# A change to a kernel

A Trainium2 kernel in raw Bass. Each change is traced through the code before it is run; then its result is given, and at the end why.

## The inputs

The reference program's inputs, by name, type and shape:

~~~text
x: float32 [4, 256, 128]
ctx_1024: float32 [4, 1601, 128]
L0_attn_Wq: float32 [128, 128]
L0_attn_Wk: float32 [128, 128]
L0_attn_Wv: float32 [128, 128]
L0_attn_Wb: float32 [4, 128]
L0_attn_conv_q: float32 [128, 4]
L0_attn_conv_k: float32 [128, 4]
L0_attn_conv_v: float32 [128, 4]
L0_attn_fir_s: float32 [4, 32, 3]
L0_attn_fir_m: float32 [4, 32, 15]
L0_attn_fir_l: float32 [4, 32, 63]
L0_attn_gate_w: float32 [4, 5, 128]
L0_attn_gate_b: float32 [4, 5]
L0_attn_log_temp: float32 [4, 1]
L0_attn_eps_param: float32 [4, 1]
L0_attn_norm_w: float32 [32]
L0_attn_Wo: float32 [128, 128]
L0_xattn_w_cq: float32 [128]
L0_xattn_b_cq: float32 []
L0_xattn_w_c: float32 [128]
L0_xattn_b_c: float32 []
L0_xattn_w_q: float32 [128]
L0_xattn_b_q: float32 []
L0_xattn_W_l: float32 [128, 512]
L0_xattn_b_l: float32 [128]
L0_ffn_gamma: float32 [128]
L0_ffn_beta: float32 [128]
L0_ffn_Wg: float32 [8, 128]
L0_ffn_bg: float32 [8]
L0_ffn_W1: float32 [8, 512, 128]
L0_ffn_b1: float32 [8, 512]
L0_ffn_W2: float32 [8, 128, 512]
L0_ffn_b2: float32 [8, 128]
L1_attn_w_qkv: float32 [128, 384]
L1_attn_b_qkv: float32 [384]
L1_attn_w_out: float32 [128, 128]
L1_attn_b_out: float32 [128]
L1_xattn_g_norm: float32 [128]
L1_xattn_null_kv: float32 [2, 64]
L1_xattn_Wq: float32 [128, 1024]
L1_xattn_Wkv: float32 [128, 2048]
L1_xattn_q_scale: float32 [64]
L1_xattn_k_scale: float32 [64]
L1_xattn_Wout: float32 [1024, 128]
L1_xattn_g_out: float32 [128]
L1_ffn_gate_w: float32 [128, 24]
L1_ffn_gate_b: float32 [24]
L1_ffn_w1: float32 [24, 128, 512]
L1_ffn_b1: float32 [24, 512]
L1_ffn_w2: float32 [24, 512, 128]
L1_ffn_b2: float32 [24, 128]
L2_attn_W_disp: float32 [128, 256]
L2_attn_W_val: float32 [128, 128]
L2_attn_rel_pos_emb: float32 [64, 16]
L2_attn_W_strain: float32 [16, 16]
L2_attn_W_pos: float32 [16, 16]
L2_attn_W_bond: float32 [16, 1]
L2_attn_W_dmg: float32 [16, 16]
L2_attn_b_dmg: float32 [16]
L2_attn_W_dmg_out: float32 [16, 1]
L2_attn_b_dmg_out: float32 [1]
L2_attn_W_cproj: float32 [128, 128]
L2_xattn_Wq: float32 [128, 128]
L2_xattn_bq: float32 [128]
L2_xattn_Wk: float32 [128, 128]
L2_xattn_bk: float32 [128]
L2_xattn_Wv: float32 [128, 128]
L2_xattn_bv: float32 [128]
L2_xattn_Wo: float32 [128, 128]
L2_xattn_bo: float32 [128]
L2_ffn_Wqkv: float32 [6, 128, 3072]
L2_ffn_q_scale: float32 [6, 64]
L2_ffn_k_scale: float32 [6, 64]
L2_ffn_Wo: float32 [6, 1024, 128]
L2_ffn_ln_g: float32 [6, 128]
L2_ffn_ln_b: float32 [6, 128]
L2_ffn_W1: float32 [6, 128, 682]
L2_ffn_b1: float32 [6, 682]
L2_ffn_W2: float32 [6, 341, 128]
L2_ffn_b2: float32 [6, 128]
L3_attn_Wr: float32 [128, 128]
L3_attn_Wk: float32 [128, 128]
L3_attn_Wv: float32 [128, 128]
L3_attn_Ww: float32 [128, 128]
L3_attn_Wo: float32 [128, 128]
L3_xattn_Wq1: float32 [16, 128, 8]
L3_xattn_bq1: float32 [16, 8]
L3_xattn_Wk1: float32 [16, 128, 8]
L3_xattn_bk1: float32 [16, 8]
L3_xattn_Wv1: float32 [16, 128, 8]
L3_xattn_bv1: float32 [16, 8]
L3_xattn_Wo1: float32 [128, 128]
L3_xattn_bo1: float32 [128]
L3_xattn_Wq2: float32 [16, 128, 8]
L3_xattn_bq2: float32 [16, 8]
L3_xattn_Wk2: float32 [16, 128, 8]
L3_xattn_bk2: float32 [16, 8]
L3_xattn_Wv2: float32 [16, 128, 8]
L3_xattn_bv2: float32 [16, 8]
L3_xattn_Wo2: float32 [128, 128]
L3_xattn_bo2: float32 [128]
L3_ffn_w_up: float32 [512, 128]
L3_ffn_w_down: float32 [128, 512]
~~~

## The kernel

This version passes the check below. Parts that the changes do not touch are left out, as marked.

~~~python
from contextlib import ExitStack
import numpy as np
import concourse.bass as bass
from concourse import mybir
F32 = mybir.dt.float32
U32 = mybir.dt.uint32
ALU = mybir.AluOpType
ACT = mybir.ActivationFunctionType
AX = mybir.AxisListType
P = 128
B = 4
T = 256
# ... lines 13 to 15 left out
S = 1601
BANK = 512
class Counter:
    def __init__(self, place, name, per=1, ahead=0):
        self.sem = place.semaphore(name)
        self.per, self.ahead = per, ahead
    def nth(self, n, it=0):
        return it * self.per + (n + self.ahead)
# ... lines 24 to 41 left out
    def counter(self, name, per=1, ahead=0):
        return Counter(self, name, per, ahead)
class Model:
    def __init__(self, nc, ctx, dram):
        place = Place(nc, ctx, "model")
        self.nc, self.dram = nc, dram
        self.X = place.sbuf("X", [P, NT, D])
# ... lines 49 to 52 left out
def load_model(m):
    nc = m.nc
    with ExitStack() as ctx:
        place = Place(nc, ctx, "load")
# ... lines 57 to 61 left out
        def _(sp):
            sp.dma_start(m.X[:, :, :], m.dram["x"].rearrange("b (u p) d -> p (b u) d", p=P)).then_inc(loaded.sem, 16)
# ... lines 64 to 77 left out
def post_norm(m, last=False):
    nc = m.nc
    with ExitStack() as ctx:
        place = Place(nc, ctx, "norm")
# ... lines 82 to 86 left out
        root_ready = place.counter("root_ready")
# ... lines 88 to 92 left out
        def _(dve):
# ... lines 94 to 102 left out
            dve.wait_ge(root_ready.sem, root_ready.nth(1))
            dve.reciprocal(rstd[:, :], rstd[:, :])
            dve.drain()
            for t in range(NT):
                dve.tensor_scalar(m.X[:, t, :], m.Y[:, t, :], mv[:, t, 0:1], rstd[:, t:t + 1],
                                  ALU.subtract, ALU.mult).then_inc(x_ready.sem, 1)
# ... lines 109 to 113 left out
        def _(act):
            act.wait_ge(var_ready.sem, var_ready.nth(1))
            act.activation(rstd[:, :], rstd[:, :], ACT.Sqrt).then_inc(root_ready.sem, 1)
# ... lines 117 to 132 left out
    def __init__(self, name, keys, heads, stride, dv, scale=1.0, context=False, biased=False, cosine=False, masked=False,
                 n_heads=16, choose=0, rotary=False, null=False, reach=None):
        self.name, self.keys, self.heads, self.stride, self.dv = name, keys, heads, stride, dv
        self.scale, self.context, self.biased, self.cosine, self.masked = scale, context, biased, cosine, masked
# ... lines 137 to 140 left out
def attention(m, a, xT, accT, neg_max_out=None, layer=0, add=False):
    nc = m.nc
    K = a.keys
# ... lines 144 to 220 left out
    before = list(prepare) + [("scores", U + i, None) for i in range(AHEAD)] + [("exp", U, None)]
    rounds = [(e, s) for s in range(-1 - early, 0) for e in (before if s == -1 else prepare)]
    after = [("invert", 0, None), ("turn_inverse", 0, None), ("skip", 0, None), ("final", 0, None)]
    with ExitStack() as ctx:
        place = Place(nc, ctx, "heads")
# ... lines 226 to 239 left out
        V = place.sbuf("V", [P, 2, KC, GC])
# ... lines 241 to 296 left out
        def _(sp):
# ... lines 298 to 305 left out
            def load(row, batch, k):
# ... lines 307 to 310 left out
                if a.biased:
                    sp.dma_start(bv[:, k, :], m.dram[a.name + "_bv"][bass.ds(row, 1), :]).then_inc(loaded[k].sem, 16)
# ... lines 313 to 490 left out
        def _(act):
# ... lines 492 to 502 left out
            def event(kind, u, j, s, b):
                k = (b + 1) % 2
                if (kind, u) in place_of and uses[place_of[kind, u]][2] == ACT_TAKES:
# ... lines 506 to 508 left out
                    elif kind == "project":
# ... lines 510 to 515 left out
                        else:
                            act.activation(KQ[:, k, c0:c], ps_p[:, 0:c - c0], ACT.Identity, bias=w[:, k, BK]).then_inc(taken[0].sem, 1)
# ... lines 518 to 527 left out
                elif kind == "root":
# ... lines 529 to 531 left out
                    act.activation(squares[:, c0:c1], squares[:, c0:c1], ACT.Ln, scale=NORM_RANGE)
                    act.drain()
                    act.activation(squares[:, c0:c1], squares[:, c0:c1], ACT.Exp, scale=-0.5).then_inc(rooted.sem, 1)
                elif kind == "exp":
# ... lines 536 to 541 left out
                    act.activation(probs[:, u % 2, lo:hi], v, ACT.Exp, bias=neg_max[:, u % 2:u % 2 + 1], scale=sign,
# ... lines 543 to 568 left out
        def _(dve):
# ... lines 570 to 585 left out
            def event(kind, u, j, s, b, g):
# ... lines 587 to 589 left out
                if isinstance(s, int) and s == -2 and kind not in starts:
# ... lines 591 to 593 left out
                    elif kind == "scale":
                        dve.drain().then_inc(scaled.sem, 1)
                elif kind == "project" and uses[place_of[kind, u]][2] == DVE_TAKES:
# ... lines 597 to 601 left out
                    else:
                        if c0 < real:
                            dve.tensor_scalar(KQ[:, k, c0:real], ps_p[:, 0:real - c0], w[:, k, BK], None, ALU.add)
                        dve.tensor_scalar(KQ[:, k, K:W], ps_p[:, K - c0:W - c0], w[:, k, BQ], sign * a.scale, ALU.add, ALU.mult)\
# ... lines 606 to 609 left out
                elif kind == "scale":
# ... lines 611 to 616 left out
                    if c1 == W:
                        dve.drain()
                        ins = dve.tensor_scalar(KQ[:, k, K:W], KQ[:, k, K:W], sign * a.scale * NORM_RANGE, None, ALU.mult)
# ... lines 620 to 625 left out
                elif kind == "scores":
# ... lines 627 to 631 left out
                    if a.masked:
                        dve.memset(least, 0.0)
                        dve.drain()
                        dve.tensor_tensor_reduce(out=masked[:, u % 2, lo:hi], in0=here, in1=mask[:, u % TB, lo:hi], scale=1.0,
# ... lines 636 to 638 left out
                    if not a.choose:
                        dve.tensor_reduce(least, here, AX.X, ALU.max, negate=True).then_inc(max_ready.sem, 1)
# ... lines 641 to 669 left out
                elif kind == "invert":
                    if not a.choose:
                        dve.wait_ge(probs_ready.sem, probs_ready.nth(0, s))
                    dve.reciprocal(inv[:, :], total[:, (b + 1) % 2, :])
# ... lines 674 to 700 left out
MASKED = -2.0 ** 100
TAKEN = -3.0e38
NORM_RANGE = float(2 ** 20)
def to_rows(m, accT, norm=None, bias=None):
    nc = m.nc
    with ExitStack() as ctx:
        place = Place(nc, ctx, "rows")
# ... lines 708 to 715 left out
        root_ready = place.counter("root_ready")
# ... lines 717 to 722 left out
        if norm is not None:
# ... lines 724 to 727 left out
            def _(act):
                act.wait_ge(var_ready.sem, var_ready.nth(1))
                act.activation(rstd[:, :], rstd[:, :], ACT.Sqrt).then_inc(root_ready.sem, 1)
        @block.vector
        def _(dve):
# ... lines 733 to 744 left out
            dve.wait_ge(root_ready.sem, root_ready.nth(1))
            dve.reciprocal(rstd[:, :], rstd[:, :])
            dve.wait_ge(gain_in.sem, gain_in.nth(16))
            dve.drain()
            for t in range(NT):
                dve.tensor_scalar(m.Y[:, t, :], m.Y[:, t, :], mv[:, t, 0:1], rstd[:, t:t + 1], ALU.subtract, ALU.mult)
# ... lines 751 to 753 left out
def add_column(m, accT, column):
    nc = m.nc
    with ExitStack() as ctx:
        place = Place(nc, ctx, "bias")
        bias = place.sbuf("bias", [P, 1])
# ... lines 759 to 761 left out
        def _(sp):
            sp.dma_start(bias[:, :], column.rearrange("(p o) -> p o", o=1)).then_inc(bias_in.sem, 16)
        @block.vector
        def _(dve):
            dve.wait_ge(bias_in.sem, bias_in.nth(16))
            dve.tensor_scalar(accT[:, :], accT[:, :], bias[:, 0:1], None, ALU.add)
CH = T // 32
def gated_delta(m):
    nc = m.nc
    with ExitStack() as outer:
        keep = Place(nc, outer, "delta")
        kT = keep.sbuf("kT", [P, CH, B, 32])
        kqT = keep.sbuf("kqT", [P, CH, 2, B, 32])
        vbT = keep.sbuf("vbT", [P, CH, B, 32])
        total = keep.sbuf("total", [P, CH, D])
        gates = keep.sbuf("gates", [P, CH, 4, 5])
        u = keep.sbuf("u", [P, CH, D])
        k = keep.sbuf("k", [P, CH, D])
        wT = keep.sbuf("wT", [P, CH, P])
        attnT = keep.sbuf("attnT", [P, CH, P])
        delta_project(m, kT, kqT, vbT, gates, total)
        delta_inverse(m, kT, kqT, vbT, u, k, wT, attnT)
        delta_scan(m, kqT, k, u, wT, attnT, gates, total)
FIR_PAD = 62
FIRS = ((0, 3), (1, 15), (5, 63))
FIR_SETS = 21
def delta_project(m, kT, kqT, vbT, gates, total):
    nc = m.nc
    H = 4
    Q, K, V, BETA = 0, 1, 2, 3
    with ExitStack() as ctx:
        place = Place(nc, ctx, "proj")
# ... lines 794 to 801 left out
        row = place.sbuf("row", [P, 60])
        small = place.sbuf("small", [P, 1])
        xpad = place.sbuf("xpad", [P, B, 3 + T])
        xc = place.sbuf("xc", [P, CH, B, 32])
        sig = place.sbuf("sig", [P, 4, B * T])
        sq = place.sbuf("sq", [P, 2, B * T])
        both = place.sbuf("both", [P, 2, B * T])
        vT = [place.sbuf(f"vT{i}", [P, B, FIR_PAD + T]) for i in range(4)]
        mid = place.sbuf("mid", [P, 15])
        middle = place.sbuf("middle", [P, B, T])
        vc = place.sbuf("vc", [P, CH, B, 32])
        fir = place.sbuf("fir", [P, 3, CH, B, 32])
        part = place.sbuf("part", [P, CH, D])
        stat = place.sbuf("stat", [P, CH, H])
        keep = place.sbuf("keep", [P, H])
        ps = [place.psum(f"ps{i}", [P, 4, BANK]) for i in range(2)]
        w_in = place.counter("w_in")
        small_in = place.counter("small_in")
        padded = place.counter("padded")
        cleared = place.counter("cleared")
        wt_ready = place.counter("wt_ready")
        made = place.counter("made")
        sig_ready = place.counter("sig_ready")
        taken = place.counter("taken")
# ... lines 826 to 831 stand in the diff
        xc_ready = place.counter("xc_ready")
        logits_made = place.counter("logits_made")
        logits_taken = place.counter("logits_taken")
        temp_ready = place.counter("temp_ready")
        shifted = place.counter("shifted")
        exp_ready = place.counter("exp_ready")
        fir_made = place.counter("fir_made")
        fir_taken = place.counter("fir_taken")
        middle_made = place.counter("middle_made")
        middle_ready = place.counter("middle_ready")
        rows_made = place.counter("rows_made")
        rows_taken = place.counter("rows_taken")
        block = ctx.enter_context(nc.Block())
        ORDER = (V, K, Q)
        at = {V: ps[0][:, 0:2, :], K: ps[0][:, 2:4, :], Q: ps[1][:, 0:2, :], BETA: ps[1][:, 2:4, :]}
        def cols(half):
            return slice(half * BANK, (half + 1) * BANK)
        def by_batch(v):
# ... lines 850 to 852 left out
        def by_chunk_of(v):
            return v.rearrange("p (b c i) -> p b c i", c=CH, i=32)
        @block.sync
        def _(sp):
            sp.dma_start(w[:, :, :], m.dram["L0_attn_proj"]).then_inc(w_in.sem, 16)
            sp.dma_start(conv[:, :, :, :].rearrange("p i j d -> p (i j d)"), m.dram["L0_attn_conv"].broadcast_to([P, 12 * D])).then_inc(w_in.sem, 16)
            sp.dma_start(coef[:, :], m.dram["L0_attn_coef"]).then_inc(small_in.sem, 16)
            sp.dma_start(mid[:, :], m.dram["L0_attn_fir_m"].rearrange("h d k -> (h d) k")).then_inc(small_in.sem, 16)
            sp.dma_start(ident32[:, :], m.dram["c_ident32"]).then_inc(small_in.sem, 16)
            sp.dma_start(same[:, :], m.dram["c_same_head32"]).then_inc(small_in.sem, 16)
            sp.dma_start(gate_w[:, :], m.dram["L0_attn_gate"]).then_inc(small_in.sem, 16)
            sp.dma_start(row[:, :], m.dram["L0_attn_row"].broadcast_to([P, 60])).then_inc(small_in.sem, 16)
            sp.wait_ge(cleared.sem, cleared.nth(1))
            sp.wait_ge(taken.sem, taken.nth(2))
            for i in range(1, 4):
                n = P - 32 * i
                sp.dma_start(vT[i][0:n, :, :], vT[0][32 * i:, :, :]).then_inc(moved.sem, 16)
                sp.dma_start(vT[i][n:, :, :], vT[0][0:32 * i, :, :]).then_inc(moved.sem, 16)
        @block.tensor
        def _(pe):
# ... lines 873 to 879 left out
            for half in range(2):
                pe.matmul(at[BETA][:, half, :], w[:, BETA, :], xpad[:, 2 * half:2 * half + 2, 3:], start=True, stop=True).then_inc(made.sem, 1)
            pe.wait_ge(small_in.sem, small_in.nth(96))
# ... lines 883 to 892 left out
            def filtered(f, half, sets):
                first, taps = FIRS[f]
                for s in sets:
                    for r in range(4):
# ... lines 897 to 899 left out
                        off = FIR_PAD - (taps - 1) + j
                        for q in range(4):
                            mm = pe.matmul(ps[half][32 * q:32 * q + 32, r, :], diag[32 * r:32 * r + 32, 4 * (first + s) + q, :],
                                           vT[(q - r) % 4][32 * r:32 * r + 32, 2 * half:2 * half + 2, off:off + T],
# ... lines 904 to 912 left out
            pe.wait_ge(root_ready.sem, root_ready.nth(1))
            filtered(0, 0, range(1)).then_inc(fir_made.sem, 1)
            pe.wait_ge(root_ready.sem, root_ready.nth(2))
            pe.wait_ge(sig_ready.sem, sig_ready.nth(8))
# ... lines 917 to 921 left out
            turned(ps[1][:, 0:2, :], vc)
            turned(ps[1][:, 2:4, :], fir[:, 0])
            filtered(2, 0, range(8, 16)).then_inc(fir_made.sem, 1)
            pe.wait_ge(rows_taken.sem, rows_taken.nth(2))
            filtered(2, 1, range(0, 8))
            pe.wait_ge(fir_taken.sem, fir_taken.nth(3))
            pe.wait_ge(middle_ready.sem, middle_ready.nth(1))
            turned(ps[0][:, 0:2, :], fir[:, 1])
            filtered(2, 1, range(8, 16)).then_inc(fir_made.sem, 1)
            pe.wait_ge(fir_taken.sem, fir_taken.nth(4))
            turned(ps[0][:, 2:4, :], fir[:, 2])
        @block.scalar
        def _(act):
            act.activation(xpad[:, :, 3:], by_batch(m.XT[:, :]), ACT.Copy).then_inc(padded.sem, 1)
            for n, i in enumerate(ORDER):
                for half in range(2):
                    act.wait_ge(made.sem, made.nth(2 * n + half + 1))
                    act.activation(sig[:, i, cols(half)], at[i][:, half, :], ACT.Sigmoid).then_inc(sig_ready.sem, 1)
# ... lines 940 to 948 stand in the diff
            act.activation(gates[:, :, :, :], gates[:, :, :, :], ACT.Exp).then_inc(exp_ready.sem, 1)
            act.wait_ge(middle_made.sem, middle_made.nth(1))
            act.activation(fir[:, 1].rearrange("p c b i -> p b c i"), middle[:, :, :].rearrange("p b (c i) -> p b c i", i=32), ACT.Copy)\
               .then_inc(middle_ready.sem, 1)
        @block.gpsimd
        def _(pool):
            pool.memset(small[:, :], 1e-6)
            pool.memset(xpad[:, :, 0:3], 0.0).then_inc(padded.sem, 1)
            pool.memset(vT[0][:, :, 0:FIR_PAD], 0.0).then_inc(cleared.sem, 1)
            pool.tensor_copy(xc[:, :, :, :].rearrange("p c b i -> p b c i"), by_chunk_of(m.XT[:, :])).then_inc(xc_ready.sem, 1)
            pool.wait_ge(small_in.sem, small_in.nth(96))
            N = FIR_SETS * 4
            pool.tensor_tensor(diag[:, :, :], ident32[:, :].rearrange("p (o c) -> p o c", o=1).broadcast_to([P, N, 32]),
                               coef[:, :].rearrange("p (n o) -> p n o", o=1).broadcast_to([P, N, 32]), ALU.mult).then_inc(diag_ready.sem, 1)
# ... lines 963 to 968 stand in the diff
                return v.rearrange("p t (h o) -> p (t h) o", o=1).broadcast_to([P, CH * H, n])
            dve.wait_ge(w_in.sem, w_in.nth(32))
            for i in ORDER:
                dve.tensor_tensor(wt[:, i, :, :], w[:, i:i + 1, :].broadcast_to([P, 4, D]), conv[:, i, :, :], ALU.mult).then_inc(wt_ready.sem, 1)
            for half in range(2):
                dve.wait_ge(sig_ready.sem, sig_ready.nth(half + 1))
                dve.tensor_tensor(vT[0][:, 2 * half:2 * half + 2, FIR_PAD:], by_batch(at[V][:, half, :]), by_batch(sig[:, V, cols(half)]), ALU.mult)\
                   .then_inc(taken.sem, 1)
            for n, i in ((0, K), (1, Q)):
                for half in range(2):
                    dve.wait_ge(sig_ready.sem, sig_ready.nth(2 * n + half + 3))
                    dve.tensor_tensor(both[:, n, cols(half)], at[i][:, half, :], sig[:, i, cols(half)], ALU.mult)
                    dve.drain()
                    dve.tensor_tensor(sq[:, n, cols(half)], both[:, n, cols(half)], both[:, n, cols(half)], ALU.mult).then_inc(sq_ready.sem, 1)
            flat = gates[:, :, :, :].rearrange("p t h g -> p (t h) g")
# ... lines 984 to 1001 stand in the diff
            for h in range(H):
                dve.tensor_scalar(gates[:, :, h, :], gates[:, :, h, :], row[:, 20 + h:21 + h], None, ALU.mult)
            dve.drain()
            dve.tensor_reduce(stat[:, :, :].rearrange("p t h -> p (t h)"), flat, AX.X, ALU.max)
            dve.drain()
            dve.tensor_tensor(flat, flat, over(stat[:, :, :], 5), ALU.subtract).then_inc(shifted.sem, 1)
            dve.tensor_scalar(row[:, 24:28], row[:, 24:28], 0.0, 0.2, ALU.max, ALU.min)
            dve.drain()
            dve.tensor_scalar(keep[:, :], row[:, 24:28], -5.0, 1.0, ALU.mult, ALU.add)
            dve.wait_ge(exp_ready.sem, exp_ready.nth(1))
            dve.tensor_reduce(stat[:, :, :].rearrange("p t h -> p (t h)"), flat, AX.X, ALU.add)
            dve.drain()
            dve.reciprocal(stat[:, :, :], stat[:, :, :])
            dve.drain()
            dve.tensor_tensor(flat, flat, over(stat[:, :, :], 5), ALU.mult)
            dve.drain()
            for h in range(H):
                dve.tensor_scalar(gates[:, :, h, :], gates[:, :, h, :], keep[:, h:h + 1], row[:, 24 + h:25 + h], ALU.mult, ALU.add)
            dve.drain()
            def collect(n):
                f, half = 2 * (n // 2), n % 2
                R = min(4, FIRS[f][1])
                dve.wait_ge(fir_made.sem, fir_made.nth(n + 1))
                dve.tensor_reduce(chunked(fir[:, f], half), ps[half][:, 0:R, :].rearrange("p r (b c i) -> p b c i r", c=CH, i=32), AX.X, ALU.add)\
                   .then_inc(fir_taken.sem, 1)
            def weighted(n, v, p):
                gate = gates[:, :, :, p:p + 1].rearrange("p t h o -> p (t h) o").broadcast_to([P, CH * H, 32])
                dve.wait_ge(rows_made.sem, rows_made.nth(n + 1))
                to = total if n == 0 else part
                dve.tensor_tensor(to[:, :, :].rearrange("p t (h d) -> p (t h) d", d=32), v.rearrange("p k (t d) -> p (k t) d", d=32), gate, ALU.mult)\
# ... lines 1032 to 1037 left out
            def tap(j):
                src = vT[0][:, :, FIR_PAD - (taps - 1) + j:FIR_PAD - (taps - 1) + j + T]
# ... lines 1040 to 1058 left out
def delta_inverse(m, kT, kqT, vbT, u, k, wT, attnT):
    nc = m.nc
    H = 4
    LEVELS = 5
    with ExitStack() as ctx:
        place = Place(nc, ctx, "tiles")
# ... lines 1065 to 1100 left out
        def _(pe):
            for i, (to, v) in enumerate(((ps[0][:, 0:2, :], kT[:, :, :, :]), (ps[1][:, 0:2, :], kqT[:, :, 0, :, :]), (ps[1][:, 2:4, :], vbT[:, :, :, :]))):
# ... lines 1103 to 1105 left out
            for g in range(2):
                pe.wait_ge(rows_taken.sem, rows_taken.nth(2 * g + 1))
                for n, c in enumerate(of(g)):
                    for h in range(H):
                        for b in range(B):
                            on, to = slice(32 * h, 32 * h + 32), slice(32 * b, 32 * b + 32)
                            pe.matmul(ps[g][to, h, 32 * n:32 * n + 32], kqT[on, c, 0, b, :], kT[on, c, b, :], start=True, stop=True,
                                      skip_group_check=True)
                            mm = pe.matmul(ps[g][to, h, P + 64 * n:P + 64 * n + 64], kT[on, c, b, :], kqT[on, c, :, b, :], start=True, stop=True,
# ... lines 1115 to 1197 left out
def delta_scan(m, kqT, k, u, wT, attnT, gates, total):
    nc = m.nc
    H = 4
    with ExitStack() as ctx:
        place = Place(nc, ctx, "scan")
# ... lines 1203 to 1205 left out
        stat = place.sbuf("stat", [P, CH, H])
        small = place.sbuf("small", [P, 1])
# ... lines 1208 to 1223 left out
        root_ready = place.counter("root_ready")
# ... lines 1225 to 1231 left out
        def over(v):
            return v.rearrange("p t (h o) -> p (t h) o", o=1).broadcast_to([P, CH * H, 32])
# ... lines 1234 to 1238 left out
        def _(pe):
            for c in range(CH):
                if c:
# ... lines 1242 to 1248 left out
                    for h in range(H):
                        for b in range(B):
                            on, to = slice(32 * h, 32 * h + 32), slice(32 * b, 32 * b + 32)
                            pe.matmul(ps_s[to, h, 32 + 32 * c:64 + 32 * c], kqT[on, c, 1, b, :], state[on, b, :], start=True, stop=True,
# ... lines 1253 to 1273 left out
            flat = oT[:, :, :, :].rearrange("p b c i -> p (b c i)")
            for t in range(NT):
                mm = pe.matmul(ps_s[:, t // 4, (t % 4) * P:(t % 4 + 1) * P], flat[:, t * P:(t + 1) * P], Wo[:, :], start=True, stop=True)
# ... lines 1277 to 1279 left out
        def _(act):
# ... lines 1281 to 1286 left out
            act.activation(stat[:, :, :], stat[:, :, :], ACT.Sqrt, bias=small[:, 0:1], scale=1.0 / 32).then_inc(root_ready.sem, 1)
# ... lines 1288 to 1295 left out
        def _(dve):
            dve.memset(small[:, :], 1e-5)
            for c in range(CH):
                if c:
                    dve.wait_ge(w_made.sem, w_made.nth(c))
                    here = u[:, c, :].rearrange("p (h d) -> p h d", d=32)
                    dve.tensor_tensor(here, here, ps_w[:, :, 0:32], ALU.subtract).then_inc(u_ready.sem, 1)
# ... lines 1303 to 1312 left out
            gate = gates[:, :, :, 3:4].rearrange("p t h o -> p (t h) o").broadcast_to([P, CH * H, 32])
# ... lines 1314 to 1317 left out
            dve.tensor_reduce(stat[:, :, :].rearrange("p t h -> p (t h)"), heads(squares[:, :, :]), AX.X, ALU.add).then_inc(mean_ready.sem, 1)
            dve.wait_ge(root_ready.sem, root_ready.nth(1))
            dve.reciprocal(stat[:, :, :], stat[:, :, :])
            dve.drain()
            dve.tensor_tensor(heads(delta[:, :, :]), heads(total[:, :, :]), over(stat[:, :, :]), ALU.mult).then_inc(normed.sem, 1)
# ... lines 1323 to 1328 left out
def bidaf(m):
    nc = m.nc
    with ExitStack() as outer:
        keep = Place(nc, outer, "bidaf")
        c2qT = keep.sbuf("c2qT", [P, B * T])
        neg_max = keep.sbuf("neg_max", [P, NT])
        attention(m, Heads("L0_xattn", S, 1, P, D, biased=True, context=True, n_heads=1), m.XT, c2qT, neg_max_out=neg_max)
        with ExitStack() as ctx:
# ... lines 1337 to 1339 left out
            bias = place.sbuf("bias", [P, 1])
# ... lines 1341 to 1343 left out
            row = place.sbuf("row", [1, B, T])
            stat = place.sbuf("stat", [1, B])
# ... lines 1346 to 1353 left out
            small_in = place.counter("small_in")
# ... lines 1355 to 1357 left out
            shifted = place.counter("shifted")
            exp_ready = place.counter("exp_ready")
# ... lines 1360 to 1365 left out
            def _(sp):
                for tile, source in [(w_c[:, :], m.dram["L0_xattn_w_c"].rearrange("(p o) -> p o", o=1)),
# ... lines 1368 to 1370 left out
                    sp.dma_start(tile, source).then_inc(small_in.sem, 16)
            @block.tensor
            def _(pe):
                pe.wait_ge(small_in.sem, small_in.nth(64))
# ... lines 1375 to 1395 left out
            def _(act):
                act.wait_ge(shifted.sem, shifted.nth(1))
                act.activation(row[:, :, :], row[:, :, :], ACT.Exp).then_inc(exp_ready.sem, 1)
            @block.vector
            def _(dve):
                dve.wait_ge(small_in.sem, small_in.nth(64))
# ... lines 1402 to 1404 left out
                dve.scalar_tensor_tensor(out=best[:, :], in0=ps_c[:, 0:NT], scalar=bias[:, 0:1], in1=neg_max[:, :],
                                         op0=ALU.add, op1=ALU.subtract).then_inc(best_ready.sem, 1)
# ... lines 1407 to 1414 left out
                ins.then_inc(shifted.sem, 1)
                dve.wait_ge(exp_ready.sem, exp_ready.nth(1))
# ... lines 1417 to 1436 left out
def moe(m, name, E, normed):
    nc = m.nc
    F = 512
    FC = F // P
# ... lines 1441 to 1447 left out
    with ExitStack() as ctx:
        place = Place(nc, ctx, "moe")
# ... lines 1450 to 1462 left out
        at = place.sbuf("at", [P, NT, 8], U32)
# ... lines 1464 to 1478 left out
        small_in = place.counter("small_in")
        var_ready = place.counter("var_ready")
        root_ready = place.counter("root_ready")
# ... lines 1482 to 1501 left out
        def _(sp):
            for tile, source in ([(affine[:, 0:1], m.dram[name + "_gamma"].rearrange("(p o) -> p o", o=1)),
# ... lines 1504 to 1508 left out
                sp.dma_start(tile, source).then_inc(small_in.sem, 16)
# ... lines 1510 to 1521 left out
        def _(dve):
            dve.sem_inc(gated.sem, gated.ahead)
            if normed:
# ... lines 1525 to 1531 left out
                dve.wait_ge(root_ready.sem, root_ready.nth(1))
                dve.reciprocal(rstd[:, :], rstd[:, :])
                dve.drain()
                for t in range(NT):
                    dve.tensor_scalar(xn[:, t, :], m.X[:, t, :], mv[:, t, 0:1], rstd[:, t:t + 1],
                                      ALU.subtract, ALU.mult).then_inc(xn_ready.sem, 1)
                dve.wait_ge(small_in.sem, small_in.nth(16 * 6))
# ... lines 1539 to 1574 left out
            else:
                dve.tensor_tensor(z[:, :], top[:, :, 1], top[:, :, 0], ALU.subtract).then_inc(exp_in.sem, 1)
# ... lines 1577 to 1583 left out
            dve.wait_ge(small_in.sem, small_in.nth(16 * (6 if normed else 4)))
# ... lines 1585 to 1610 left out
        def _(act):
            if normed:
                act.wait_ge(var_ready.sem, var_ready.nth(1))
                act.activation(rstd[:, :], rstd[:, :], ACT.Sqrt).then_inc(root_ready.sem, 1)
            act.wait_ge(exp_in.sem, exp_in.nth(1))
            v = scores[:, :, :] if normed else z[:, :]
            act.activation(v, v, ACT.Exp).then_inc(exp_out.sem, 1)
# ... lines 1618 to 1628 left out
        def _(pe):
# ... lines 1630 to 1637 left out
            pe.wait_ge(small_in.sem, small_in.nth(16 * (6 if normed else 4)))
# ... lines 1639 to 1687 left out
def narrow_attention(m, a, qsrc, result=None):
    nc = m.nc
    H, DH, G = 4, 8, 4
    K = a.keys
# ... lines 1692 to 1695 left out
    scale = DH ** -0.5
    pairs = [(c, min(c + 2, KC)) for c in range(0, KC, 2)]
    J = len(pairs)
# ... lines 1699 to 1781 left out
    with ExitStack() as ctx:
        place = Place(nc, ctx, "narrow")
# ... lines 1784 to 1792 left out
        V = place.sbuf("V", [P, 2, KC, 16, 32])
# ... lines 1794 to 2012 left out
        def _(act):
# ... lines 2014 to 2016 left out
            for e in plan:
# ... lines 2018 to 2030 left out
                elif kind == "turned":
# ... lines 2032 to 2043 left out
                    else:
                        bank = full_t(act, e)
                        act.activation(probsT[0:high, c % PROBS, h, 0:wide], bank[0:high, 0:wide], ACT.Exp).then_inc(t_taken_act.sem, 1)
# ... lines 2047 to 2052 left out
        def _(dve):
            dve.wait_ge(loaded.sem, loaded.nth(LOADS))
            dve.tensor_scalar(cols[:, 0:G // SETS], cols[:, 0:G // SETS], -scale, None, ALU.mult).then_inc(scaled.sem, 1)
            dve.wait_ge(cleared.sem, cleared.nth(1))
            for e in plan:
                kind, s, n = e
                b, g = s // G, s % G
                if kind == "value":
# ... lines 2061 to 2065 left out
                    bias = rows[0:high, 0:D].rearrange("p (o h v) -> p o h v", o=1, v=DH).broadcast_to([high, c1 - c0, 16, DH])
# ... lines 2067 to 2069 left out
                elif kind == "scores":
# ... lines 2071 to 2075 left out
                    if a.masked:
                        at = 0
                        for u in range(TB):
                            lo, hi = a.reach[u]
                            ins = dve.tensor_tensor_reduce(out=masked[:, (N * s + n) % 8, u, lo:hi], in0=bank[:, at:at + hi - lo], in1=mask[:, u, lo:hi],
                                                           scale=1.0, scalar=-MASKED, op0=ALU.add, op1=ALU.min,
# ... lines 2082 to 2086 left out
                    elif t is None:
                        wide = rest[1] - rest[0]
                        dve.tensor_reduce(part[:, s % 2, :, h, piece], bank[:, 0:TB * wide].rearrange("p (t k) -> p t k", k=wide),
                                          AX.X, ALU.min).then_inc(s_taken.sem, 1)
                    else:
                        dve.tensor_reduce(part[:, s % 2, t, h, piece:piece + 1], bank[:, :], AX.X, ALU.min).then_inc(s_taken.sem, 1)
                    if not a.masked and n == N - 1:
                        dve.drain()
                        dve.tensor_reduce(top[:, s % 2, :, :].rearrange("p t (h r) -> p t h r", r=32)[:, :, :, DH],
                                          part[:, s % 2, :, :, :], AX.X, ALU.min).then_inc(top_ready.sem, 1)
                elif kind == "lift":
                    bank = full_s(dve, e)
                    dve.tensor_tensor(Q2[:, s % RING, :], bank[:, 0:T], KQ_of(s)[:, K:], ALU.subtract).then_inc(s_taken.sem, 1)
                elif kind == "turned" and a.masked:
# ... lines 2101 to 2106 left out
                    flat = lambda v: v.rearrange("p c q -> p (c q)")[:, 0:wide]
# ... lines 2108 to 2134 left out
        place = Place(nc, ctx, "cosine")
# ... lines 2136 to 2139 left out
def wide_attention(m, xnT):
    nc = m.nc
    K = S + 1
# ... lines 2143 to 2201 left out
    with ExitStack() as ctx:
        place = Place(nc, ctx, "wide")
# ... lines 2204 to 2215 left out
        V = place.sbuf("V", [P, 2, KC, 256])
# ... lines 2217 to 2383 left out
        def _(act):
            act.preload_act_table_set("natural_log_exp_and_others")
            act.wait_ge(cleared.sem, cleared.nth(2))
            for e in plan:
# ... lines 2388 to 2406 left out
                elif kind == "root":
# ... lines 2408 to 2412 left out
                    act.activation(rn[:, :, :], ss[:, :, :], ACT.Exp, scale=-0.5).then_inc(rooted.sem, 1)
# ... lines 2414 to 2464 left out
        def _(dve):
# ... lines 2466 to 2469 left out
            for e in plan:
# ... lines 2471 to 2494 left out
                elif kind == "max1":
# ... lines 2496 to 2498 left out
                    dve.tensor_reduce(nm[:, n % 2, i, 0:1], ps_s[i][:, :], AX.X, ALU.max, negate=True).then_inc(max_ready[i].sem, 1)
# ... lines 2500 to 2534 left out
def norm_rows(m, gain_dram):
    nc = m.nc
    with ExitStack() as ctx:
        place = Place(nc, ctx, "rows")
# ... lines 2539 to 2544 left out
        root_ready = place.counter("root_ready")
# ... lines 2546 to 2550 left out
        def _(act):
            act.wait_ge(var_ready.sem, var_ready.nth(1))
            act.activation(rstd[:, :], rstd[:, :], ACT.Sqrt).then_inc(root_ready.sem, 1)
        @block.vector
        def _(dve):
# ... lines 2556 to 2562 left out
            dve.wait_ge(root_ready.sem, root_ready.nth(1))
# ... lines 2564 to 2571 left out
def normed_columns(m, xnT, gain_dram):
    nc = m.nc
    with ExitStack() as ctx:
        place = Place(nc, ctx, "normed")
# ... lines 2576 to 2583 left out
        root_ready = place.counter("root_ready")
# ... lines 2585 to 2591 left out
        def _(dve):
# ... lines 2593 to 2599 left out
            dve.wait_ge(root_ready.sem, root_ready.nth(1))
            dve.reciprocal(rstd[:, :], rstd[:, :])
            dve.drain()
            for t in range(NT):
                dve.tensor_scalar(xn[:, t, :], m.X[:, t, :], mv[:, t, 0:1], rstd[:, t:t + 1],
                                  ALU.subtract, ALU.mult).then_inc(xn_ready.sem, 1)
# ... lines 2606 to 2611 left out
        def _(act):
            act.wait_ge(var_ready.sem, var_ready.nth(1))
            act.activation(rstd[:, :], rstd[:, :], ACT.Sqrt).then_inc(root_ready.sem, 1)
# ... lines 2615 to 2621 left out
def peridynamic(m):
    nc = m.nc
    J = 64
    H = 16
# ... lines 2626 to 2631 left out
    with ExitStack() as outer:
        keep = Place(nc, outer, "peri")
# ... lines 2634 to 2645 left out
def peridynamic_project(m, moved, value, pos, b_dmg):
    nc = m.nc
    G, J, PAD = 2, 64, 63
    with ExitStack() as ctx:
        place = Place(nc, ctx, "project")
# ... lines 2651 to 2688 left out
        def _(dve):
            dve.memset(moved[:, :, :, :, 0:PAD], 0.0)
            dve.memset(value[:, :, 0:PAD], 0.0)
            for n, (what, i, half) in enumerate(jobs):
# ... lines 2693 to 2695 left out
                both = ps[:, n % 2, :].rearrange("p (b t) -> p b t", b=2)
# ... lines 2697 to 2705 left out
def peridynamic_bonds(m, moved, pos, b_dmg, logits, damage):
    nc = m.nc
    G, J, PAD, JB = 2, 64, 63, 16
# ... lines 2709 to 2726 left out
    with ExitStack() as ctx:
        place = Place(nc, ctx, "bonds")
# ... lines 2729 to 2744 left out
        def sides(i):
            g, jb, p, c = units[i]
            j, t0 = jb * JB + 4 * c + p, first(jb)
            both = moved[:, g, :, :, :].rearrange("p b k t -> p k b t")
# ... lines 2749 to 2764 left out
        def _(dve):
            for kind, i in plan:
                if kind == "unit" and not by_pool(i):
# ... lines 2768 to 2770 left out
                    dve.tensor_tensor(out, window, here, ALU.subtract).then_inc(strain_dve.sem, 1)
# ... lines 2772 to 2828 left out
def peridynamic_softmax(m, logits, damage):
    nc = m.nc
    J, H = 64, 16
    with ExitStack() as ctx:
        place = Place(nc, ctx, "weights")
        mask = place.sbuf("mask", [P, J])
        b_out = place.sbuf("b_out", [P, 1])
        stat = place.sbuf("stat", [P, NT, H])
        small_in = place.counter("small_in")
        damage_ready = place.counter("damage_ready")
        shifted = place.counter("shifted")
# ... lines 2840 to 2842 left out
        def _(sp):
            sp.dma_start(mask[:, :], m.dram["L2_attn_mask"]).then_inc(small_in.sem, 16)
            sp.dma_start(b_out[:, :], m.dram["L2_attn_b_dmg_out"].rearrange("(o d) -> o d", o=1).broadcast_to([P, 1]))\
              .then_inc(small_in.sem, 16)
        @block.scalar
        def _(act):
            act.wait_ge(small_in.sem, small_in.nth(32))
# ... lines 2850 to 2852 left out
            for t in range(NT):
                act.wait_ge(shifted.sem, shifted.nth(t + 1))
                act.activation(logits[:, t, :, :], logits[:, t, :, :], ACT.Exp).then_inc(exp_l.sem, 1)
        @block.vector
        def _(dve):
            dve.wait_ge(small_in.sem, small_in.nth(32))
            for t in range(NT):
# ... lines 2860 to 2869 left out
                over = stat[:, t:t + 1, :].broadcast_to([P, J, H])
                dve.tensor_tensor(logits[:, t, :, :], logits[:, t, :, :], over, ALU.subtract).then_inc(shifted.sem, 1)
            for t in range(NT):
# ... lines 2873 to 2877 left out
                over = stat[:, t:t + 1, :].broadcast_to([P, J, H])
                dve.tensor_tensor(logits[:, t, :, :], logits[:, t, :, :], over, ALU.mult)
def peridynamic_gather(m, weights, value):
    nc = m.nc
    J, H, JB = 64, 16, 8
    NB = J // JB
    RING = 4
    with ExitStack() as ctx:
        place = Place(nc, ctx, "gather")
# ... lines 2887 to 2894 left out
        small_in = place.counter("small_in")
# ... lines 2896 to 2912 left out
        def _(sp):
            sp.dma_start(spread[:, :, :], m.dram["L2_attn_spread2"]).then_inc(small_in.sem, 16)
            sp.dma_start(ident4[:, :], m.dram["L2_attn_ident4"]).then_inc(small_in.sem, 16)
            for c in range(4):
                sp.dma_start(Wc[32 * c:32 * c + 32, :, :], m.dram["L2_attn_W_cproj"].rearrange("(r p) d -> p r d", p=32))\
                  .then_inc(small_in.sem, 16)
        @block.tensor
        def _(pe):
# ... lines 2921 to 2927 left out
            pe.wait_ge(small_in.sem, small_in.nth(16 * 6))
            pe.wait_ge(wT_ready.sem, wT_ready.nth(NTURN))
            def spread_out(n):
# ... lines 2931 to 2936 left out
                for r in range(2):
                    row = slice(64 * q + 32 * r, 64 * q + 32 * r + 32)
# ... lines 2939 to 2942 left out
            def add(n):
# ... lines 2944 to 2948 left out
                for s in range(2):
                    c = 2 * (n % 2) + s
                    for r in range(4):
                        row = slice(32 * r, 32 * r + 32)
# ... lines 2953 to 3004 left out
        place = Place(m.nc, ctx, "topk")
# ... lines 3006 to 3010 left out
def local_transformer(m):
    nc = m.nc
    with ExitStack() as ctx:
        place = Place(nc, ctx, "local")
        Z = place.sbuf("Z", [P, B * T])
        shifted = place.sbuf("shifted", [P, B * T])
# ... lines 3017 to 3040 left out
        place = Place(m.nc, ctx, "begin")
# ... lines 3042 to 3056 left out
def window_attention(m, Z, xs, KT, factors, mask, weights):
    nc = m.nc
    H, DH, PAIRS = 16, 64, 8
# ... lines 3060 to 3070 left out
    with ExitStack() as ctx:
        place = Place(nc, ctx, "window")
# ... lines 3073 to 3095 left out
        root_ready = place.counter("root_ready")
# ... lines 3097 to 3172 left out
        def _(act):
            act.preload_act_table_set("natural_log_exp_and_others")
            act.activation(xs[0:D // 2, :, WIN:], Z[0:D // 2, :].rearrange("p (b t) -> p b t", t=T), ACT.Copy).then_inc(xs_ready.sem, 1)
            for e in plan:
# ... lines 3177 to 3181 left out
                elif kind == "root":
# ... lines 3183 to 3185 left out
                    act.activation(ss[:, n % 2, :, :], ss[:, n % 2, :, :], ACT.Exp, scale=-0.5).then_inc(root_ready.sem, 1)
# ... lines 3187 to 3207 left out
        def _(pool):
            for e in plan:
# ... lines 3210 to 3214 left out
                elif kind in ("root", "rest"):
                    i = int(kind == "root")
                    if i:
                        pool.drain()
                        pool.wait_ge(root_ready.sem, root_ready.nth(n + 1))
# ... lines 3220 to 3222 left out
                elif kind == "s":
                    pool.wait_ge(masked_ready.sem, masked_ready.nth(n + 1))
                    v = masked[:, n % 2, :, :, :].rearrange("p h a d -> p (h a) d")
                    over = top[:, n % 2, :, :].rearrange("p h (a o) -> p (h a) o", o=1).broadcast_to([P, H, DH])
                    pool.tensor_tensor(v, v, over, ALU.subtract).then_inc(lowered.sem, 1)
        @block.vector
        def _(dve):
# ... lines 3230 to 3235 left out
            for e in plan:
# ... lines 3237 to 3253 left out
                elif kind == "s":
                    slot = full(dve, e)
                    both = masked[:, n % 2, :, :, :].rearrange("p h a d -> p (h a) d")
# ... lines 3257 to 3260 left out
                    dve.tensor_reduce(top[:, n % 2, :, :].rearrange("p h a -> p (h a)"), both, AX.X, ALU.max).then_inc(masked_ready.sem, 1)
# ... lines 3262 to 3278 left out
def gated_ffn(m, Z, xs, layer, weights):
    nc = m.nc
    FC = 3
# ... lines 3282 to 3284 left out
    with ExitStack() as ctx:
        place = Place(nc, ctx, "gated")
# ... lines 3287 to 3303 left out
        root_ready = place.counter("root_ready")
# ... lines 3305 to 3319 left out
        def _(dve):
# ... lines 3321 to 3335 left out
            for half in range(2):
                dve.wait_ge(root_ready.sem, root_ready.nth(half + 1))
# ... lines 3338 to 3357 left out
        def _(act):
            act.activation(xs[0:D // 2, :], Z[0:D // 2, :], ACT.Copy).then_inc(xs_ready.sem, 1)
            for half in range(2):
                act.wait_ge(var_taken.sem, var_taken.nth(half + 1))
                act.activation(work[:, halves[half]], work[:, halves[half]], ACT.Sqrt).then_inc(root_ready.sem, 1)
# ... lines 3363 to 3395 left out
def linear_recurrence(m):
    nc = m.nc
    HALVES = B * T // BANK
    with ExitStack() as ctx:
        place = Place(nc, ctx, "recur")
# ... lines 3401 to 3403 left out
        kT = place.sbuf("kT", [P, B * T])
        vT = place.sbuf("vT", [P, B * T])
# ... lines 3406 to 3421 left out
        root_ready = place.counter("root_ready")
# ... lines 3423 to 3450 left out
        def _(act):
# ... lines 3452 to 3458 left out
            act.activation(ms[:, :], ms[:, :], ACT.Sqrt).then_inc(root_ready.sem, 1)
        @block.vector
        def _(dve):
# ... lines 3462 to 3478 left out
            dve.wait_ge(root_ready.sem, root_ready.nth(1))
# ... lines 3480 to 3486 left out
        place = Place(m.nc, ctx, "double")
# ... lines 3488 to 3490 left out
def ternary_ffn(m):
    nc = m.nc
    F = 512
    FC = F // P
    with ExitStack() as ctx:
        place = Place(nc, ctx, "ternary")
        w = place.sbuf("w", [P, 2, FC * P])
        wq = place.sbuf("wq", [P, 2, FC * P])
        small = place.sbuf("small", [P, FC * P])
# ... lines 3500 to 3517 left out
        root_ready = place.counter("root_ready")
# ... lines 3519 to 3535 left out
        def _(dve):
            dve.tensor_tensor(sq[:, :, :], m.X[:, :, :], m.X[:, :, :], ALU.mult)
            dve.drain()
            dve.tensor_reduce(rms[:, :], sq[:, :, :], AX.X, ALU.add).then_inc(square_ready.sem, 1)
# ... lines 3540 to 3633 left out
def attention_layout(wq, wk, wv, wo, heads, bq=None, bk=None, bv=None, q_scale=None, k_scale=None):
# ... lines 3635 to 3644 left out
    both = np.concatenate([side(wq), side(wk), values] + columns, axis=2)
# ... lines 3646 to 3666 left out
def attention_inputs(x):
# ... lines 3668 to 3671 left out
    bias = x["L1_attn_b_qkv"].reshape(3, 16, 8)
# ... lines 3673 to 3751 left out
def constants():
# ... lines 3753 to 3757 left out
    scale = base[None, :] ** ((np.arange(T) - T // 2) / 16)[:, None]
    freqs, scale = np.tile(freqs, (1, 2)).astype(np.float64), np.tile(scale, (1, 2))
# ... lines 3760 to 3805 left out
~~~

## The check

Each version is built for the chip and then run in the instruction-level simulator with its race detector on. The run must end, and the outputs must be finite and agree with the reference within bounds. A version can fail by a data race, a semaphore race, a deadlock, NaN or inf, wrong values, a read of memory that it has not written, or a refusal by the build. The simulator fills memory that was never written with NaN and refuses most reads of bytes that still belong to an earlier tile. The race detector takes semaphore waits and drains, with what follows from them, as order. Queue order serves between TensorE's matmuls and transposes, except in the row-tile case below; on another engine it does not order a compute instruction's write after an earlier compute instruction's read, whatever the distance. It also counts as data races, when nothing orders them, two engines on one PSUM bank and 32-partition quadrant, reads included; two matmuls from different row tiles of one tiling mode into one bank and quadrant; and two Pool instructions in which different Q7 cores both read or both write the same 16 partitions, the cores being counted from each operand's start partition. A wait on an engine's compute instruction covers its earlier compute instructions. Most reads of SBUF or PSUM bytes last written under another tensor's name are refused, padding included.

## Change 1, to the kernel above

~~~diff
--- before.py
+++ after.py
@@ -826,6 +826,7 @@
         sq_ready = place.counter("sq_ready")
         sums_made = place.counter("sums_made")
         root_ready = place.counter("root_ready")
+        k_ready = place.counter("k_ready")
         diag_ready = place.counter("diag_ready")
         moved = place.counter("moved")
         vc_ready = place.counter("vc_ready")
@@ -940,9 +941,12 @@
             for half in range(2):
                 act.wait_ge(made.sem, made.nth(7 + half))
                 act.activation(sig[:, BETA, cols(half)], at[BETA][:, half, :], ACT.Sigmoid).then_inc(sig_ready.sem, 1)
+            act.preload_act_table_set("natural_log_exp_and_others")
             for n, i in ((0, K), (1, Q)):
                 act.wait_ge(sums_made.sem, sums_made.nth(n + 1))
-                act.activation(sig[:, i, :], at[i].rearrange("p h c -> p (h c)"), ACT.Sqrt, bias=small[:, 0:1]).then_inc(root_ready.sem, 1)
+                act.activation(sig[:, i, :], at[i].rearrange("p h c -> p (h c)"), ACT.Ln, bias=small[:, 0:1])
+                act.drain()
+                act.activation(sig[:, i, :], sig[:, i, :], ACT.Exp, scale=-0.5).then_inc(root_ready.sem, 1)
             act.wait_ge(small_in.sem, small_in.nth(96))
             act.activation(row[:, 20:24], row[:, 20:24], ACT.Exp, scale=-1.0).then_inc(temp_ready.sem, 1)
             act.wait_ge(shifted.sem, shifted.nth(1))
@@ -963,6 +967,12 @@
             pool.wait_ge(taken.sem, taken.nth(2))
             pool.tensor_copy(vc[:, :, :, :].rearrange("p c b i -> p b c i"),
                              vT[0][:, :, FIR_PAD:].rearrange("p b (c i) -> p b c i", i=32)).then_inc(vc_ready.sem, 1)
+            pool.wait_ge(sig_ready.sem, sig_ready.nth(8))
+            pool.tensor_tensor(vbT[:, :, :, :].rearrange("p c b i -> p b c i"),
+                               vT[0][:, :, FIR_PAD:].rearrange("p b (c i) -> p b c i", i=32), by_chunk_of(sig[:, BETA, :]), ALU.mult)
+            pool.wait_ge(k_ready.sem, k_ready.nth(1))
+            pool.tensor_tensor(kqT[:, :, 0, :, :].rearrange("p c b i -> p b c i"), kT[:, :, :, :].rearrange("p c b i -> p b c i"),
+                               by_chunk_of(sig[:, BETA, :]), ALU.mult)
         @block.vector
         def _(dve):
             def over(v, n):
@@ -984,18 +994,11 @@
             dve.wait_ge(logits_made.sem, logits_made.nth(1))
             dve.tensor_tensor(gates[:, :, :, :].rearrange("p t h g -> p t (h g)"), ps[0][:, 0, 0:160].rearrange("p (t g) -> p t g", g=20),
                               row[:, 0:20].rearrange("p (o h) -> p o h", o=1).broadcast_to([P, CH, 20]), ALU.add).then_inc(logits_taken.sem, 1)
-            dve.wait_ge(sig_ready.sem, sig_ready.nth(8))
-            dve.tensor_tensor(vbT[:, :, :, :].rearrange("p c b i -> p b c i"),
-                              vT[0][:, :, FIR_PAD:].rearrange("p b (c i) -> p b c i", i=32), by_chunk_of(sig[:, BETA, :]), ALU.mult)
             for n, i in ((0, K), (1, Q)):
                 dve.wait_ge(root_ready.sem, root_ready.nth(n + 1))
-                dve.reciprocal(sig[:, i, :], sig[:, i, :])
-                dve.drain()
                 if i == K:
-                    dve.tensor_tensor(kT[:, :, :, :].rearrange("p c b i -> p b c i"), by_chunk_of(both[:, n, :]), by_chunk_of(sig[:, i, :]), ALU.mult)
-                    dve.drain()
-                    dve.tensor_tensor(kqT[:, :, 0, :, :].rearrange("p c b i -> p b c i"), kT[:, :, :, :].rearrange("p c b i -> p b c i"),
-                                      by_chunk_of(sig[:, BETA, :]), ALU.mult)
+                    dve.tensor_tensor(kT[:, :, :, :].rearrange("p c b i -> p b c i"), by_chunk_of(both[:, n, :]), by_chunk_of(sig[:, i, :]), ALU.mult)\
+                       .then_inc(k_ready.sem, 1)
                 else:
                     dve.tensor_tensor(kqT[:, :, 1, :, :].rearrange("p c b i -> p b c i"), by_chunk_of(both[:, n, :]), by_chunk_of(sig[:, i, :]), ALU.mult)
             dve.wait_ge(temp_ready.sem, temp_ready.nth(1))
~~~

### Trace

1. Hunks in order.
 - `k_ready` is a new counter.
 - ACT: a table preload after the BETA sigmoids. Sqrt becomes Ln, drain, Exp(scale -0.5) on `sig[:, i, :]`, and `root_ready` moves to the Exp.
 - Pool: gains the products `vbT` (waits `sig_ready` 8) and `kqT[:, :, 0]` (waits `k_ready` 1).
 - DVE: loses the `sig_ready` 8 wait, the `vbT` product, two reciprocals with one drain each, the drain after `kT`, and the `kqT[:, :, 0]` product. `kT` now increments `k_ready`.

2. ACT, n=0, K. After `sums_made` 1, Ln reads `at[K]` = ps[0] banks 2 and 3, adds `small` = 1e-6 and writes `sig[:, K, :]`. Was anyone still reading `sig[:, K, :]`? DVE read it for `both`, drained, then squared with `sq_ready`. The sums are named for those squares, but their matmul lines are left out. The printed passing Sqrt wrote the same bytes at the same point, so the first write has not moved. The in-place Exp follows `act.drain()`, which closes Ln's write before Exp's read and rewrite. n=1 does the same with ps[1] banks 0 and 1.

3. Is PSUM released too early? PE waits `root_ready` 1 before `filtered(0, 0, ...)` writes ps[0] banks 0 to 3. The increment sits on the Exp, behind the drain that completes Ln's bank read, so the release is later than before, never earlier. Counts stay at 1 and 2, as DVE and PE expect.

4. Value: exp(-0.5·ln(s + 1e-6)) is 1/sqrt(s + 1e-6), which was Sqrt then reciprocal. For s=0, ln(1e-6) ≈ -13.8 and the Exp gives 1000, finite. For s=1 the result is 1. The Trainium skill's page "ScalarE: Activation LUTs" puts exp and ln both in the named set, and copy in every set, so the later Exp and Copy calls fit too. The sigmoids precede the preload. Exp's measured error of at most 165 ULP near its tested range is about 2e-5 relative, which is small for a norm factor.

5. Pool, `vbT`. Inputs are `vT[0]` from column 62 and `sig[:, BETA, :]`; all are SBUF, in an fp32 multiply with the same shape [P, 4, 8, 32], legal for Pool. `vT[0]` was written by DVE under `taken`, and Pool has waited for 2. `sig_ready` reaches 6 with V, K, Q and 8 with the two BETA halves, so waiting for 8 covers both. Does ACT rewrite BETA? Its later writes name only i = K and Q. The shifting DMAs only read `vT[0]`.

6. Pool, `kqT[:, :, 0]`. `kT` is written by DVE with `.then_inc(k_ready.sem, 1)`, one increment, awaited as 1. DVE writes `kqT[:, :, 1]` meanwhile. Per chunk, index 0 covers 128 elements and index 1 the next 128, so they are disjoint. Both products start at partition 0, so each Q7 core keeps its own 16 partitions. All DVE needs before `k_ready` is `root_ready` 1 and `logits_made`. Pool has by then already issued `xc_ready`, `diag_ready` and `vc_ready`, so no cycle is visible.

7. The removed `sig_ready` 8 wait on DVE: what else leaned on it? PE has its own `pe.wait_ge(sig_ready.sem, sig_ready.nth(8))` before the ps[1] work, and DVE's `collect` of those banks waits for `fir_made`. The printed DVE lines read BETA nowhere else. Lines 1032 to 1037 and 1040 to 1058 are left out, and nothing is concluded from them.

8. The removed drains on DVE. The queue now reads:
 - `tensor_tensor(gates..., ps[0]..., row..., ALU.add).then_inc(logits_taken.sem, 1)`
 - wait `root_ready` 1, then the `kT` product
 - wait `root_ready` 2, then the `kqT[:, :, 1]` product
 - wait `temp_ready` 1
 - `dve.tensor_scalar(gates[:, :, h, :], gates[:, :, h, :], row[:, 20 + h:21 + h], ...)` for h = 0 to 3.

 Line numbers confirm that the `for h` loop follows the `temp_ready` wait directly, since the diff covers 984 to 1001 and the loop is at 1002. Which drain orders the gates add before the h=0 read of `gates`? Formerly it was either reciprocal's drain or the one after `kT`. Now there is none. The first drain left comes after the h loop.

9. Could a semaphore chain replace it? `root_ready` 1 and 2 come from ACT after `sums_made` 1 and 2, and `temp_ready` comes from ACT after `small_in`. ACT waits for nothing from the gates add here. That add's own signal is `logits_taken`. If PE waits for it before issuing the Q sums, then `sums_made` 2, `root_ready` 2 and the loop would follow. PE lines 883 to 892 and 904 to 912 are left out, so that place is unseen. The printed need for `logits_taken` is `filtered(0, 0, ...)`, which overwrites ps[0] bank 0 and comes after the `root_ready` 1 wait. A wait serving it need not stand before the sums. DVE's squares for K and Q both precede the add, so the sums do not need it either.

10. Does DVE's queue serve instead? "VectorE: DVE Perf Modes" says that the drain shown after each op does not make a same-engine read after write safe, and asks for a semaphore; its measurement also found that one intervening op removed staleness. Two products intervene here, so silicon may read good bytes. The check counts waits and drains as order, not distance. The h loop also rewrites the same `gates` bytes, a second unordered pair.

11. Other pairs that lost drains: `both[:, 1, half 1]` is written, then drained before its `sq`, so the `kqT[:, :, 1]` product reads it safely. The `kT` product now reads `sig[:, K, :]` only after ACT's `root_ready`. `kT` is not read again by DVE in the printed lines. Only `gates` is exposed.

12. Weighing: the ACT rewrite, the Pool products and the counts hold. The strongest fault is the add into `gates` followed by the in-place scaling with all three intervening drains gone. It is met at h=0 unless an unseen PE wait on `logits_taken` precedes the Q sums, or the detector lets distance order a read after a write. The forecast is a data race on `gates`.

Verdict before the run: it fails with a data race (chance of passing: 34 in 100).

### Result

The version failed with a data race.

~~~text
RaceCondition: Single-core race (core 0)
READ(delta3_gates) without proper synchronization with prior op WRITE(delta3_gates) which is DVE instruction #15, but this READ is only synchronized with DVE instructions through #14.
Prior Instruction I-816 : DVE TensorTensor wait:S[proj4_logits_made]>=1 out=[dt.float32@delta3_gates_set:[[160, 128], [1, 160]]] in=[dt.float32@proj4_ps0_set:[[2048, 128], [1, 160]], dt.float32@proj4_row_set:[[60, 128], [0, 8], [1, 20]]] op=AluOpType.add  update:S[proj4_logits_taken]++1
Current Instruction I-822 : DVE TensorScalarPtr wait:S[proj4_temp_ready]>=1 out=[dt.float32@delta3_gates_set:[[160, 128], [20, 8], [1, 5]]] in=[dt.float32@delta3_gates_set:[[160, 128], [20, 8], [1, 5]], dt.float32@proj4_row_set+20:[[60, 128], [1, 1]]] op0=AluOpType.mult reverse0=False op1=AluOpType.bypass reverse1=False apply_transpose=False is_tensor_scalar_addr=False is_scalar_tensor_tensor=False is_tensor_tensor_scan=False negate_second_output=False 
~~~

## Trying a fix

Step 8 of the trace found it. The write is DVE instruction #15, I-816, the add into `delta3_gates`; the unordered read is I-822, the h=0 scaling after `temp_ready` 1, synchronized only through #14. A repair must supply one DVE drain between them; directly before the h loop it also covers every h.

~~~diff
--- before.py
+++ after.py
@@ -1003,4 +1003,5 @@
                     dve.tensor_tensor(kqT[:, :, 1, :, :].rearrange("p c b i -> p b c i"), by_chunk_of(both[:, n, :]), by_chunk_of(sig[:, i, :]), ALU.mult)
             dve.wait_ge(temp_ready.sem, temp_ready.nth(1))
+            dve.drain()
             for h in range(H):
                 dve.tensor_scalar(gates[:, :, h, :], gates[:, :, h, :], row[:, 20 + h:21 + h], None, ALU.mult)
~~~

The drain completes the add into `gates` before the first scaling reads and rewrites it. It changes no count and no space, and waits only on earlier DVE work, so it adds no cycle. What remains is a second fault behind the first: the end of the Pool products against later readers, the unseen DVE lines, or the accuracy of the Ln and Exp pair. The block's end likely orders the Pool products. Chance of passing: 84 in 100.

The patched version passed the check.

The run confirms that a drain before the h loop closes the pair and that the check finds no second fault; the patched version was not run on a chip. The drain cures it and keeps the whole change. "A repair must supply one DVE drain" is too strong: a DVE wait on `logits_taken` 1 would order the add too. The drain also waits for both products; directly after the add it would not.

## Why change 1 failed

The deciding rule is the check's: waits and drains order instructions on VectorE, and queue position does not order a read after an earlier write.

In the passing kernel three drains protected these lines: one after each `dve.reciprocal(sig[:, i, :], sig[:, i, :])` and one after the `kT` product.

For the chip, the VectorE page's one-op measurement leaves harm unsettled with two products between; not run on a chip.

The trace in hindsight. Step 8 decided it, by asking which drain still separated the add from the h loop. The result settles step 9's doubt: no unseen wait on `logits_taken` put the add before `root_ready` 2 or `temp_ready`. It also settles step 10's: distance did not count.

Step 6 is false in "All DVE needs before `k_ready` is `root_ready` 1 and `logits_made`": the queue must also pass `w_in` 32 and `sig_ready` 1 to 6.

Step 3's "writes ps[0] banks 0 to 3" rests on left-out lines. `FIRS[0]` has 3 taps and `collect` reads R = 3 banks, so likely 0 to 2. Steps 2 and 9 also leaned on left-out PE lines.

To carry over. When a change moves work off VectorE and deletes its drains, list every earlier DVE read and write that those drains also covered, and find a remaining drain or covering wait before the next access that conflicts with it: a read or write after a write, or a write after a read.
